# A change to a kernel

A Trainium2 kernel in raw Bass. Each change is traced through the code before it is run; then its result is given, and at the end why.

## The inputs

From the reference program:

~~~python
kernel_name = 'mk_seq_postln_d2_jaxref_r8_bca8c4'
~~~

The reference program's inputs, by name, type and shape:

~~~text
L0_attn_x: float32 [4, 1024, 256]
L0_attn_W_in: float32 [256, 1216]
L0_attn_W_out: float32 [512, 256]
L0_attn_dt_bias: float32 [64]
L0_attn_A_log: float32 [64]
L0_attn_D_param: float32 [64]
L0_attn_B_bias: float32 [64, 64]
L0_attn_C_bias: float32 [64, 64]
L0_attn_rope_freqs: float32 [64, 32]
L0_attn_norm_w: float32 [512]
L0_ffn_gate_weight: float32 [8, 256]
L0_ffn_gate_lora_A: float32 [16, 256]
L0_ffn_gate_lora_B: float32 [8, 16]
L0_ffn_gate_up_proj: float32 [8, 256, 256]
L0_ffn_down_proj: float32 [8, 128, 256]
L0_ffn_gup_lora_A: float32 [8, 16, 256]
L0_ffn_gup_lora_B: float32 [8, 256, 16]
L0_ffn_down_lora_A: float32 [8, 16, 128]
L0_ffn_down_lora_B: float32 [8, 256, 16]
L1_attn_w_qkv: float32 [256, 384]
L1_attn_k_pos: float32 [8, 16, 8]
L1_attn_v_pos: float32 [8, 16, 8]
L1_attn_k_cw1: float32 [128, 128]
L1_attn_k_cb1: float32 [128]
L1_attn_k_cw2: float32 [128, 8]
L1_attn_k_cb2: float32 [8]
L1_attn_v_cw1: float32 [128, 128]
L1_attn_v_cb1: float32 [128]
L1_attn_v_cw2: float32 [128, 8]
L1_attn_v_cb2: float32 [8]
L1_attn_mem_ck: float32 [8, 1, 8]
L1_attn_mem_cv: float32 [8, 1, 8]
L1_attn_w_gate: float32 [256, 96]
L1_attn_b_gate: float32 [96]
L1_attn_w_out: float32 [256, 256]
L1_ffn_ln1_w: float32 [256]
L1_ffn_ln2_w: float32 [256]
L1_ffn_kv_d_w: float32 [256, 64]
L1_ffn_q_d_w: float32 [256, 64]
L1_ffn_k_u_w: float32 [64, 128]
L1_ffn_v_u_w: float32 [64, 256]
L1_ffn_q_u_w: float32 [64, 128]
L1_ffn_rope_k_w: float32 [256, 128]
L1_ffn_rope_q_w: float32 [64, 128]
L1_ffn_o_w: float32 [256, 256]
L1_ffn_sh_gate: float32 [256, 128]
L1_ffn_sh_up: float32 [256, 128]
L1_ffn_sh_down: float32 [128, 256]
L1_ffn_r_gate: float32 [7, 256, 128]
L1_ffn_r_up: float32 [7, 256, 128]
L1_ffn_r_down: float32 [7, 128, 256]
L1_ffn_router_w: float32 [256, 7]
L1_ffn_router_b: float32 [7]
~~~

## The kernel

This version passes the check below. Parts that the changes do not touch are left out, as marked.

~~~python
from contextlib import ExitStack, contextmanager
import numpy as np
import concourse.bass as bass
from concourse import mybir
ALU = mybir.AluOpType
ACT = mybir.ActivationFunctionType
AX = mybir.AxisListType.X
F32 = mybir.dt.float32
BF16 = mybir.dt.bfloat16
U32 = mybir.dt.uint32
P = 128
BATCH, T, D = 4, 1024, 256
NT = T // P
KD = D // P
LN_EPS = 1e-5
class Cursor:
    def __init__(self, eng, sem):
        self.eng, self.sem, self.base, self.n = eng, sem, 0, 0
    def next(self, k=1):
        self.n += k
        return self.base + self.n
# ... lines 22 to 29 left out
def loop(eng, count, *cursors):
    outer = [(c.base, c.n) for c, _ in cursors]
    with eng.Fori(0, count) as i:
        for (c, per), (base, n) in zip(cursors, outer):
            c.base, c.n = base + n + i * per, 0
        yield i
        for k, (c, per) in enumerate(cursors):
            assert c.n == per, f"cursor {k} ({c.sem}): {c.n} signals in an iteration, not {per}"
    for (c, per), (base, n) in zip(cursors, outer):
        c.base, c.n = base, n + count * per
def moe_stage(nc, x_in, res_in, x_out, router, gate_up, down, lora=None, rms_w=None, router_b=None):
    E, I, R = 8, 128, 16
# ... lines 42 to 48 left out
        def sb(name, shape, dt=F32):
            return ctx.enter_context(nc.sbuf_tensor(name, shape, dt))
# ... lines 51 to 58 left out
        ident = sb(tag + "ident", [P, P])
# ... lines 60 to 87 left out
        ps = [ctx.enter_context(nc.psum_tensor(tag + f"ps{i}", [P, 512], F32)) for i in range(8)]
        s_apart = sem(tag + "apart")
# ... lines 90 to 455 left out
FAR = -1e15
# ... lines 457 to 463 stand in the diff
    def __init__(self, nc, ctx, tag, rows, qk_rows, dv, window, masks):
        def sb(name, shape, dt=F32):
            return ctx.enter_context(nc.sbuf_tensor(tag + name, shape, dt))
        self.R, self.RW, self.DV, self.window = rows, qk_rows, dv, window
        self.qst = [sb(f"qst{i}", [P, NT, P], BF16) for i in range(2)]
        self.kst = [sb(f"kst{i}", [P, NT, P], BF16) for i in range(2)]
        self.QT = [sb(f"QT{i}", [P, T], BF16) for i in range(2)]
        self.KT = [sb(f"KT{i}", [P, T], BF16) for i in range(2)]
        self.V = sb("V", [P, NT, masks["heads"], dv + 1])
        self.PT = sb("PT", [P, 36, P])
        self.nb = 2 if window else 1
        self.mp = sb("mp", [P, 2, self.nb, NT])
        self.nm = sb("nm", [P, self.nb, NT])
        self.rem = sb("rem", [P, self.nb, NT])
# ... lines 478 to 498 stand in the diff
        self.pe.sem_inc(self.s["apart"], 1)
        for n, (st, rows) in enumerate(((self.qst, self.R), (self.kst, self.R))):
            self.pe.wait_ge(self.s["turn_copied"], self.pc["turn_copied"].next())
            out = self.ps[n].bitcast_bf16
            for c in range(NT):
                mm = pe.transpose(out[0:rows, c * P:(c + 1) * P], st[q][:, c, 0:rows], self.ident[:, :])
            mm.then_inc(self.s["turned"], 1)
    def pe_maxT(self):
        self.pe.wait_ge(self.s["max_split"], self.pc["max_split"].next())
        self.pe.sem_inc(self.s["apart"], 1)
# ... lines 509 to 602 stand in the diff
            self.act.wait_ge(self.s["ST_ready"], self.ac["ST_ready"].next())
            act.activation(self.PT[:, o:o + tn, :], self.ps[5 + n % 2].f32[:, 0:tn * P], ACT.Exp)\
               .then_inc(self.s["P_ready"], 1)
            n += 1
        if self.window:
            for j2 in range(0, NT, 2):
                w = 4 if j2 + 2 < NT else 3
                self.act.wait_ge(self.s["ST_ready"], self.ac["ST_ready"].next())
                act.activation(self.PW[:, j2:j2 + 2, :, :].rearrange("p a e t -> p (a e) t")[:, 0:w, :],
                               self.ps[5 + n % 2].f32[:, 0:w * P], ACT.Exp).then_inc(self.s["P_ready"], 1)
# ... lines 613 to 626 stand in the diff
        dve, own = self.dve, self.own
        n = 0
        for i, k0, kn, part in causal_scores():
            self.dve.wait_ge(self.s["S_ready"], self.dc["S_ready"].next())
            ins = dve.tensor_reduce(self.mp[:, part, 0, i:i + 1], self.ps[3 + n % 2].f32[:, 0:kn * P], AX, ALU.max)
            ins.then_inc(self.s["S_taken"], 1)
# ... lines 633 to 641 left out
        dve.tensor_tensor(self.nm[:, :, :], self.mp[:, 0, :, :], self.mp[:, 1, :, :], ALU.max).then_inc(self.s["own_dve"], 1)
        dve.wait_ge(self.s["own_dve"], own.next())
        dve.tensor_scalar(self.mb[:, 0, :, :], self.nm[:, :, :], -1.0, None, ALU.mult).then_inc(self.s["own_dve"], 1)
# ... lines 645 to 648 left out
        dve.tensor_copy(self.mb[:, 1, :, :], self.rem[:, :, :]).then_inc(self.s["own_dve"], 1)
        dve.wait_ge(self.s["own_dve"], own.next())
        dve.sem_inc(self.s["max_split"], 1)
    def dve_maxT(self):
        self.dve.wait_ge(self.s["maxT_ready"], self.dc["maxT_ready"].next())
        src = self.ps[2].bitcast_bf16[0:self.MR, 0:P].rearrange("r (o t) -> r o t", o=1).broadcast_to([self.MR, NT, P])
        for n in range(self.nb):
# ... lines 656 to 671 stand in the diff
        self.f32 = t
# ... lines 673 to 684 left out
def attention_constants(pool, own, ident, identf, ones, rowmask, mask, nb):
    W = 64
    pool.memset(identf[:, :], 0.0).then_inc(own.sem, 1)
    pool.wait_ge(own.sem, own.next())
    pool.affine_select(out=identf[:, :], in_=identf[:, :], compare_op=ALU.not_equal,
                       fill=1.0, base=0, pattern=[[-1, P]], channel_multiplier=1).then_inc(own.sem, 1)
# ... lines 691 to 704 stand in the diff
        pool.wait_ge(own.sem, own.next())
    pool.memset(ones[:, :], 1.0).then_inc(own.sem, 1)
    pool.wait_ge(own.sem, own.next())
    for n in range(nb):
        pool.memset(rowmask[n][:, :, :], 0.0).then_inc(own.sem, 1)
        pool.wait_ge(own.sem, own.next())
        for part in range(2):
# ... lines 712 to 715 left out
def ssd_stage(nc, x_in, x_out, w):
    H, N, HD, J = 64, 64, 8, 32
# ... lines 718 to 725 left out
    with ExitStack() as ctx:
        def sb(name, shape, dt=F32):
            return ctx.enter_context(nc.sbuf_tensor("s_" + name, shape, dt))
# ... lines 729 to 740 left out
        E = [sb(f"E{i}", [P, T]) for i in range(2)]
# ... lines 742 to 747 left out
        ones = sb("ones", [H, 1])
# ... lines 749 to 765 left out
        ident = sb("ident", [P, P])
# ... lines 767 to 774 left out
        sel = [[sb(f"sel{i}{h}", [H, P]) for h in range(2)] for i in range(2)]
# ... lines 776 to 791 left out
        ps = [ctx.enter_context(nc.psum_tensor(f"s_ps{i}", [P, 512], F32)) for i in range(8)]
# ... lines 793 to 819 left out
                    sp.sem_inc(s["apart"], 1)
                    sp.dma_start(o_v[b], xin[:, :, :]).then_inc(s["stored"], 16)
                    sp.wait_ge(s["stored"], stored.next(16))
                    sp.sem_inc(s["apart"], 1)
# ... lines 824 to 1158 left out
                    dve.tensor_reduce(par[:, hh, 0:1], idp[:, hh:H:2], AX, ALU.add).then_inc(s["own_dve"], 1)
                    dve.wait_ge(s["own_dve"], own.next())
                dve.tensor_copy(par[:, :, 1:N], par[:, :, 0:1].broadcast_to([H, 2, N - 1])).then_inc(s["own_dve"], 1)
# ... lines 1162 to 1213 left out
                    dve.tensor_scalar(laT, dtT[:, :], negA[:, 0:1], None, ALU.mult).then_inc(s["own_dve"], 1)
                    dve.wait_ge(s["own_dve"], own.next())
                    dve.tensor_tensor_scan(LT[:, :], cmask[:, :], laT, 0.0, ALU.mult, ALU.add).then_inc(s["own_dve"], 1)
# ... lines 1217 to 1239 left out
                    dve.tensor_scalar(nL[:, :, :], Ltok[:, :, :], -1.0, None, ALU.mult).then_inc(s["own_dve"], 1)
# ... lines 1241 to 1275 left out
                            dve.sem_inc(s["S_ready"], 1)
# ... lines 1277 to 1302 left out
                    dve.tensor_tensor(Y[:, :, :], Y[:, :, :], Z[:, :, :], ALU.mult).then_inc(s["own_dve"], 1)
# ... lines 1304 to 1331 left out
def nsa_stage(nc, x_in, x_out, kv_rows, w):
    NH, KV, G, DH = 32, 8, 4, 8
# ... lines 1334 to 1340 left out
    with ExitStack() as ctx:
        def sb(name, shape, dt=F32):
            return ctx.enter_context(nc.sbuf_tensor("n_" + name, shape, dt))
        ident = sb("ident", [P, P], BF16)
        identf = sb("identf", [P, P])
        ones = sb("ones", [4 * NT, P], BF16)
        rowmask = [sb(f"rowmask{n}", [4 * NT, NT, P], BF16) for n in range(2)]
# ... lines 1348 to 1354 stand in the diff
        QTf = sb("QTf", [P, KD, T])
# ... lines 1356 to 1409 left out
        apart = A.s["apart"]
        x_v = x_in.rearrange("(b c p) d -> b p c d", p=P, c=NT)
        o_v = x_out.rearrange("(b c p) d -> b p c d", p=P, c=NT)
        NPIECE = len(causal_probs()) + NT // 2
        def cur(eng, *which):
            return [Cursor(eng, s[n]) for n in which]
        with nc.Block() as block:
# ... lines 1417 to 1443 left out
            def _(pool):
# ... lines 1445 to 1481 left out
                    pool.tensor_copy(A.kst[q][:, :, NB:], ownb[:, :, :]).then_inc(A.s["own_pool"], 1)
# ... lines 1483 to 1487 left out
                def stage(kv, g, q):
                    def qpart(x):
                        return x[:, :, bass.ds(kv * G * DH + g * DH, DH)].rearrange("p c (o d) -> p c o d", o=1)
                    def kpart(x):
                        return x[:, :, bass.ds(kv * DH, DH)].rearrange("p c (o d) -> p c o d", o=1)
                    qs = A.qst[q][:, :, 0:6 * DH].rearrange("p c (a d) -> p c a d", d=DH)
                    ks = A.kst[q][:, :, 0:6 * DH].rearrange("p c (a d) -> p c a d", d=DH)
                    for a in range(3):
                        pool.tensor_copy(qs[:, :, a:a + 1, :], qpart(Qp[a]))
                    for a in range(2):
                        pool.tensor_copy(qs[:, :, 3 + a:4 + a, :], qpart(Qp[a]))
                    pool.tensor_copy(qs[:, :, 5:6, :], qpart(Qp[0]))
                    pool.tensor_copy(ks[:, :, 0:3, :], kpart(Kp[0]).broadcast_to([P, NT, 3, DH]))
                    pool.tensor_copy(ks[:, :, 3:5, :], kpart(Kp[1]).broadcast_to([P, NT, 2, DH]))
                    pool.tensor_copy(ks[:, :, 5:6, :], kpart(Kp[2]))
                    pool.tensor_copy(A.qst[q][:, :, NB:].rearrange("p c (o j) -> p c o j", o=1),
                                     MS[:, :, bass.ds(kv, 1), :]).then_inc(A.s["staged"], 1)
                with loop(pool, BATCH, (split, 1), (tc, 2 * NH)) as b:
# ... lines 1506 to 1519 stand in the diff
            @block.tensor
            def _(pe):
                A.pe_cursors(pe)
                pc = A.pc
# ... lines 1524 to 1528 left out
                with loop(pe, BATCH, (xl, 16), (trc, 4), (tokt, 8), (qTc, 4), (kvl, 1), (kbt, 1), (hidd, 2), (ckt, 1),
# ... lines 1530 to 1536 stand in the diff
                        for c in range(4):
                            mm = pe.transpose(ps[j].f32[:, c * P:(c + 1) * P], xin[:, h * 4 + c, k * P:(k + 1) * P],
                                              identf[:, :])
# ... lines 1540 to 1575 left out
                    for hk in range(2):
                        with loop(pe, G, (cst, 8), (cexp, 1), (ptc, 8), (oct_, 1)) as hm:
# ... lines 1578 to 1586 left out
                            for c in range(NT):
# ... lines 1588 to 1592 left out
                                pe.wait_ge(s["pt_copied"], ((b * KV + hk * G + hm) * 8 + c + 1) + 2)
                                for g in range(G):
                                    o = (c * G + g) * DH
                                    mm = pe.matmul(ps[4].f32[:, o:o + DH], PCT[c % 2][:, g, :],
                                                   CV[:, bass.ds(hk * G + hm, 1), :], start=True, stop=True)
# ... lines 1598 to 1619 stand in the diff
                    for j in range(4):
# ... lines 1621 to 1634 left out
            def _(act):
# ... lines 1636 to 1642 left out
                with loop(act, BATCH, (tr, 4), (qTr, 4), (hidr, 2), (csub, KV), (isub, KV), (ptr, 8 * KV), (graw, 1),
# ... lines 1644 to 1659 left out
                    with loop(act, KV, (csub, 1), (isub, 1), (ptr, 8)):
                        act.wait_ge(s["c_sub"], csub.next())
                        act.activation(PC, PC, ACT.Exp).then_inc(s["c_exp"], 1)
                        for c in range(NT):
                            if c == 1:
                                act.wait_ge(s["i_sub"], isub.next())
                                act.activation(imp[:, :, :], imp[:, :, :], ACT.Exp, scale=0.25).then_inc(s["i_exp"], 1)
# ... lines 1667 to 1681 stand in the diff
                        act.copy(OT[:, k, h * 512:(h + 1) * 512], ps[j].f32[:, :]).then_inc(s["OT_copied"], 1)
# ... lines 1683 to 1685 left out
            def _(dve):
                A.dve_cursors(dve)
                dc, own = A.dc, A.own
# ... lines 1689 to 1700 left out
                dve.sem_inc(s["oc_taken"], 1)
# ... lines 1702 to 1708 stand in the diff
                        bank = ps[4 + c % 2].f32
                        dve.tensor_scalar(QKV[:, c, 0:QW], bank[:, 0:QW], SCALE, None, ALU.mult)
                        dve.tensor_copy(QKV[:, c, QW:], bank[:, QW:QW + 2 * DK])
# ... lines 1712 to 1729 left out
                        dve.tensor_tensor(t0, x2, si, ALU.mult).then_inc(A.s["own_dve"], 1)
                        dve.wait_ge(A.s["own_dve"], own.next())
                        dve.tensor_tensor(o1, o1, t0, ALU.subtract).then_inc(A.s["own_dve"], 1)
                        dve.wait_ge(A.s["own_dve"], own.next())
                        dve.tensor_tensor(o2, x2, co, ALU.mult)
                        dve.tensor_tensor(t1, x1, si, ALU.mult).then_inc(A.s["own_dve"], 1)
                        dve.wait_ge(A.s["own_dve"], own.next())
                        dve.tensor_tensor(o2, o2, t1, ALU.add).then_inc(A.s["own_dve"], 1)
# ... lines 1738 to 1761 left out
                    with loop(dve, KV, (csr, 8), (cstk, 8), (cexp, 1), (iexp, 1), (ocr, 1), (own, 16)) as kv:
# ... lines 1763 to 1771 left out
                        dve.tensor_reduce(cmx[:, :, :], CS, AX, ALU.max).then_inc(A.s["own_dve"], 1)
# ... lines 1773 to 1779 left out
                        dve.tensor_reduce(m2[:, :, :], imp[:, :, :], AX, ALU.max).then_inc(A.s["own_dve"], 1)
# ... lines 1781 to 1784 left out
                        dve.tensor_reduce(rc[:, :, :], PC, AX, ALU.add).then_inc(A.s["own_dve"], 1)
# ... lines 1786 to 1789 left out
                        dve.tensor_reduce(ri[:, :, :], imp[:, :, :], AX, ALU.add).then_inc(A.s["own_dve"], 1)
# ... lines 1791 to 1806 left out
                        dve.tensor_scalar(mr[:, :, :], mr[:, :, :], 0.0, None, ALU.is_lt).then_inc(A.s["own_dve"], 1)
# ... lines 1808 to 1817 left out
                        dve.tensor_scalar(MS[:, :, bass.ds(kv, 1), :].rearrange("p c o j -> p c (o j)"),
                                          val[:, :, :], -1.0, -FAR, ALU.add, ALU.mult).then_inc(A.s["own_dve"], 1)
                        dve.wait_ge(A.s["own_dve"], own.next())
                        dve.wait_ge(s["oc_ready"], ocr.next())
                        dve.tensor_tensor(Oc[:, :, bass.ds(kv * G * DH, G * DH)].rearrange("p c (g d) -> p c g d", g=G),
                                          ps[4].f32[:, 0:NT * G * DH].rearrange("p (c g d) -> p c g d", c=NT, g=G),
                                          rc[:, :, :].rearrange("p (c g) o -> p c g o", g=G).broadcast_to([P, NT, G, DH]),
# ... lines 1825 to 1838 stand in the diff
                    dve.wait_ge(A.s["PV_taken"], (b + 1) * NH + 1)
# ... lines 1840 to 1844 left out
                    dve.tensor_tensor(Oc[:, :, :], Oc[:, :, :], Of[:, :, :], ALU.add).then_inc(A.s["own_dve"], 1)
# ... lines 1846 to 1873 left out
def mla_stage(nc, x_in, h_out, r_out, w):
    NH, HD, RD, LAT = 16, 16, 8, 64
    with ExitStack() as ctx:
        def sb(name, shape, dt=F32):
            return ctx.enter_context(nc.sbuf_tensor("a_" + name, shape, dt))
# ... lines 1879 to 1898 left out
        ident = sb("ident", [P, P], BF16)
        identf = sb("identf", [P, P])
        ones = sb("ones", [2 * NT, P], BF16)
        rowmask = [sb("rowmask", [2 * NT, NT, P], BF16)]
# ... lines 1903 to 1909 stand in the diff
        apart = A.s["apart"]
# ... lines 1911 to 1913 left out
        NPIECE = len(causal_probs())
        def cur(eng, *which):
            return [Cursor(eng, s[n]) for n in which]
        with nc.Block() as block:
# ... lines 1918 to 1940 left out
            def _(pool):
# ... lines 1942 to 1951 left out
                def stage(h, q):
                    def part(x):
                        return x[:, :, bass.ds(h * HD, HD)].rearrange("p c (o d) -> p c o d", o=1)
                    qs = A.qst[q][:, :, 0:96].rearrange("p c (a d) -> p c a d", d=HD)
                    ks = A.kst[q][:, :, 0:96].rearrange("p c (a d) -> p c a d", d=HD)
                    for a in range(3):
                        pool.tensor_copy(qs[:, :, a:a + 1, :], part(Qp[a]))
                    for a in range(2):
                        pool.tensor_copy(qs[:, :, 3 + a:4 + a, :], part(Qp[a]))
                    pool.tensor_copy(qs[:, :, 5:6, :], part(Qp[0]))
                    pool.tensor_copy(ks[:, :, 0:3, :], part(Kp[0]).broadcast_to([P, NT, 3, HD]))
                    pool.tensor_copy(ks[:, :, 3:5, :], part(Kp[1]).broadcast_to([P, NT, 2, HD]))
                    pool.tensor_copy(ks[:, :, 5:6, :], part(Kp[2])).then_inc(A.s["staged"], 1)
                with loop(pool, BATCH, (split, 1), (tc, 2 * NH)) as b:
# ... lines 1966 to 1977 stand in the diff
            @block.tensor
            def _(pe):
# ... lines 1980 to 1984 left out
                pc = A.pc
# ... lines 1986 to 1992 stand in the diff
                        for c in range(4):
                            mm = pe.transpose(ps[j].f32[:, c * P:(c + 1) * P], xn[:, h * 4 + c, k * P:(k + 1) * P],
                                              identf[:, :])
# ... lines 1996 to 2003 left out
                    for c in range(NT):
# ... lines 2005 to 2012 left out
                                           start=(k == 0), stop=(k == KD - 1))
# ... lines 2014 to 2033 stand in the diff
# ... lines 2034 to 2048 left out
            def _(act):
                A.act_cursors(act)
                ac = A.ac
                sm, tr, latr, OTr = cur(act, "sum", "transposed", "lat_ready", "OT_ready")
                act.wait_ge(s["const"], 1)
                with loop(act, BATCH, (sm, 1), (tr, 4), (latr, 2), (OTr, 4), (ac["turned"], 2 * NH),
# ... lines 2055 to 2058 left out
                    for j in range(4):
                        k, h = j // 2, j % 2
                        act.wait_ge(s["transposed"], tr.next())
                        act.copy(xnT[:, k, h * 512:(h + 1) * 512], ps[j].f32[:, :]).then_inc(s["xT_copied"], 1)
# ... lines 2063 to 2077 stand in the diff
                        act.copy(OT[:, k, h * 512:(h + 1) * 512], ps[j].f32[:, :]).then_inc(s["OT_copied"], 1)
            @block.vector
            def _(dve):
                A.dve_cursors(dve)
                dc, own = A.dc, A.own
                xl, root, tokr, outr = cur(dve, "x_loaded", "root", "tok_ready", "out_ready")
# ... lines 2084 to 2090 stand in the diff
                    dve.wait_ge(A.s["own_dve"], own.next())
                    dve.tensor_reduce(ss[:, :, :], O[:, :, :], AX, ALU.add).then_inc(s["sum"], 1)
                    dve.wait_ge(s["root"], root.next())
                    dve.reciprocal(rs[:, :, :], rs[:, :, :]).then_inc(A.s["own_dve"], 1)
# ... lines 2095 to 2100 left out
                    for c in range(NT):
                        o = 3 * (c % 2)
                        dve.wait_ge(s["tok_ready"], tokr.next())
                        def heads(bank, lo, n):
# ... lines 2105 to 2121 left out
                        dve.tensor_tensor(tmp[:, 1, :, :, :], x2, si, ALU.mult).then_inc(A.s["own_dve"], 1)
                        dve.wait_ge(A.s["own_dve"], own.next())
                        dve.tensor_tensor(x1, x1, co, ALU.mult).then_inc(A.s["own_dve"], 1)
                        dve.wait_ge(A.s["own_dve"], own.next())
                        dve.tensor_tensor(x2, x2, co, ALU.mult).then_inc(A.s["own_dve"], 1)
                        dve.wait_ge(A.s["own_dve"], own.next())
                        dve.tensor_tensor(x1, x1, tmp[:, 1, :, :, :], ALU.subtract).then_inc(A.s["own_dve"], 1)
                        dve.wait_ge(A.s["own_dve"], own.next())
                        dve.tensor_tensor(x2, x2, tmp[:, 0, :, :, :], ALU.add).then_inc(A.s["own_dve"], 1)
# ... lines 2131 to 2134 left out
                    for X, parts in ((Q, Qp), (K, Kp)):
                        split3(own, dve, [a[:, :, :] for a in parts], O[:, :, :],
# ... lines 2137 to 2150 stand in the diff
                        if c % 2 == 0:
# ... lines 2152 to 2223 left out
~~~

## The check

Each version is built for the chip and then run in the instruction-level simulator with its race detector on. The run must end, and the outputs must be finite and agree with the reference within bounds. A version can fail by a data race, a semaphore race, a deadlock, NaN or inf, wrong values, a read of memory that it has not written, or a refusal by the build. The simulator fills memory that was never written with NaN and refuses most reads of bytes that still belong to an earlier tile.

## Change 1, to the kernel above

~~~diff
--- before.py
+++ after.py
@@ -457,7 +457,7 @@
 def causal_scores():
     return [(i, 4 * part, min(i + 1 - 4 * part, 4), part) for i in range(NT) for part in range(i // 4 + 1)]
 def causal_probs():
-    return [(j, t0, min(NT - t0, 4)) for j in range(NT) for t0 in range(j, NT, 4)]
+    return [(j, max(j, 4 * h), 4 * h + 4 - max(j, 4 * h)) for j in range(NT) for h in range(j // 4, 2)]
 def causal_block(j, i):
     return sum(NT - a for a in range(j)) + i - j
 class Attention:
@@ -478,21 +478,25 @@
         self.mb = sb("mb", [P, 2, self.nb, NT], BF16)
         self.MR = 2 * self.nb * NT
         self.Mt = [sb(f"Mt{i}", [self.MR, NT, P], BF16) for i in range(self.nb)]
+        self.Vst = [sb(f"Vst{i}", [P, NT, dv + 1]) for i in range(2)]
+        self.OR = (self.nb - 1) * 64 + 32 + dv + 1
+        self.Orows = sb("Orows", [self.OR, 512])
         self.rden = sb("rden", [P, self.nb, NT, 1])
         if window:
             self.PW = sb("PW", [P, NT, 2, P])
         self.ident = masks["ident"]
+        self.identf = masks["identf"]
         self.ones = masks["ones"]
         self.rowmask = masks["rowmask"]
         self.mask = masks["mask"]
         self.ps = masks["ps"]
         names = ("staged turned turn_copied max_split maxT_ready Mt_ready S_ready S_taken ST_ready "
-                 "P_ready PV_ready PV_taken own_dve own_act own_pool apart").split()
+                 "P_ready PV_ready PV_copied out_turned PV_taken own_dve own_act own_pool apart").split()
         self.s = stage_semaphores(nc, ctx, tag, names)
     def pe_cursors(self, pe):
         self.pe = pe
         self.pc = {n: Cursor(pe, self.s[n]) for n in
-                   ("staged", "turn_copied", "max_split", "Mt_ready", "S_taken", "P_ready", "PV_taken")}
+                   ("staged", "turn_copied", "max_split", "Mt_ready", "S_taken", "P_ready", "PV_taken", "PV_copied")}
     def pe_turn(self, q):
         pe = self.pe
         self.pe.wait_ge(self.s["staged"], self.pc["staged"].next())
@@ -509,94 +513,120 @@
         self.pe.transpose(self.ps[2].bitcast_bf16[0:self.MR, 0:P],
                           self.mb[:, :, :, :].rearrange("p a b c -> p (a b c)"),
                           self.ident[:, :]).then_inc(self.s["maxT_ready"], 1)
-    def pe_scores(self, q, copied):
-        pe, R, RW = self.pe, self.R, self.RW
-        QT, KT, mask, ident = self.QT[q], self.KT[q], self.mask, self.ident
-        pe.wait_ge(self.s["turn_copied"], copied)
-        n = 0
-        for i, k0, kn, part in causal_scores():
-            bank = self.ps[3 + n % 2].f32
-            n += 1
-            self.pe.wait_ge(self.s["S_taken"], self.pc["S_taken"].next())
+    def pe_score_pieces(self):
+        return len(causal_scores()) + (NT // 2 if self.window else 0)
+    def pe_scores_piece(self, q, n):
+        pe, QT, KT, mask, ident = self.pe, self.QT[q], self.KT[q], self.mask, self.ident
+        bank = self.ps[3 + n % 2].f32
+        pe.wait_ge(self.s["S_taken"], self.pc["S_taken"].next())
+        causal = causal_scores()
+        if n < len(causal):
+            i, k0, kn, part = causal[n]
             diag = k0 + kn - 1 == i
-            mm = pe.matmul(bank[:, 0:kn * P], QT[0:R, i * P:(i + 1) * P], KT[0:R, k0 * P:(k0 + kn) * P],
+            mm = pe.matmul(bank[:, 0:kn * P], QT[0:self.R, i * P:(i + 1) * P], KT[0:self.R, k0 * P:(k0 + kn) * P],
                            start=True, stop=not diag)
             if diag:
                 mm = pe.matmul(bank[:, (kn - 1) * P:kn * P], ident[:, :], mask[:, 0, :], start=False, stop=True)
-            mm.then_inc(self.s["S_ready"], 1)
-        if self.window:
-            for i2 in range(0, NT, 2):
-                bank = self.ps[3 + n % 2].f32
-                n += 1
-                self.pe.wait_ge(self.s["S_taken"], self.pc["S_taken"].next())
-                for a in range(2):
-                    i = i2 + a
-                    k0 = max(i - 1, 0)
-                    for e, kt in enumerate((k0, i)):
-                        pe.matmul(bank[:, (2 * a + e) * P:(2 * a + e + 1) * P], QT[0:RW, i * P:(i + 1) * P],
-                                  KT[0:RW, kt * P:(kt + 1) * P], start=True, stop=False)
-                        mm = pe.matmul(bank[:, (2 * a + e) * P:(2 * a + e + 1) * P], ident[:, :],
-                                       mask[:, (4 if i == 0 else 2) if e == 0 else 5, :], start=False, stop=True)
-                mm.then_inc(self.s["S_ready"], 1)
-    def pe_probs(self, q):
-        pe, R, RW = self.pe, self.R, self.RW
-        QT, KT, mask, ident = self.QT[q], self.KT[q], self.mask, self.ident
-        self.pe.wait_ge(self.s["Mt_ready"], self.pc["Mt_ready"].next())
-        n = 0
-        for j, t0, tn in causal_probs():
-            bank = self.ps[5 + n % 2].f32
-            n += 1
-            self.pe.wait_ge(self.s["P_ready"], self.pc["P_ready"].next())
-            pe.matmul(bank[:, 0:tn * P], KT[0:R, j * P:(j + 1) * P], QT[0:R, t0 * P:(t0 + tn) * P],
+        else:
+            for a in range(2):
+                i = 2 * (n - len(causal)) + a
+                queries = QT[0:self.RW, i * P:(i + 1) * P]
+                if i == 0:
+                    for e in range(2):
+                        out = bank[:, e * P:(e + 1) * P]
+                        pe.matmul(out, queries, KT[0:self.RW, 0:P], start=True, stop=False)
+                        mm = pe.matmul(out, ident[:, :], mask[:, 6 - e, :], start=False, stop=True)
+                else:
+                    out = bank[:, 2 * a * P:2 * (a + 1) * P]
+                    pe.matmul(out, queries, KT[0:self.RW, (i - 1) * P:(i + 1) * P], start=True, stop=False)
+                    mm = pe.matmul(out, ident[:, :], mask[:, 4:6, :], start=False, stop=True)
+        mm.then_inc(self.s["S_ready"], 1)
+    def pe_scores(self, q, copied):
+        self.pe.wait_ge(self.s["turn_copied"], copied)
+        for n in range(self.pe_score_pieces()):
+            self.pe_scores_piece(q, n)
+    def pe_probs_piece(self, q, n):
+        pe, QT, KT, mask, ident = self.pe, self.QT[q], self.KT[q], self.mask, self.ident
+        bank = self.ps[5 + n % 2].f32
+        pe.wait_ge(self.s["P_ready"], self.pc["P_ready"].next())
+        causal = causal_probs()
+        if n < len(causal):
+            j, t0, tn = causal[n]
+            out = bank[:, 0:tn * P]
+            pe.matmul(out, KT[0:self.R, j * P:(j + 1) * P], QT[0:self.R, t0 * P:(t0 + tn) * P],
                       start=True, stop=False)
-            mm = pe.matmul(bank[:, 0:tn * P], self.ones[:, :], self.Mt[0][:, t0:t0 + tn, :],
-                           start=False, stop=t0 != j)
+            mm = pe.matmul(out, self.ones[:, :], self.Mt[0][:, t0:t0 + tn, :], start=False, stop=t0 != j)
             if t0 == j:
                 mm = pe.matmul(bank[:, 0:P], ident[:, :], mask[:, 1, :], start=False, stop=True)
-            mm.then_inc(self.s["ST_ready"], 1)
-        if self.window:
-            for j2 in range(0, NT, 2):
-                bank = self.ps[5 + n % 2].f32
-                n += 1
-                self.pe.wait_ge(self.s["P_ready"], self.pc["P_ready"].next())
-                for a in range(2):
-                    j = j2 + a
-                    for e in range(2):
-                        i = j + e
-                        if i == NT:
-                            continue
-                        out = bank[:, (2 * a + e) * P:(2 * a + e + 1) * P]
-                        pe.matmul(out, KT[0:RW, j * P:(j + 1) * P], QT[0:RW, i * P:(i + 1) * P], start=True, stop=False)
-                        pe.matmul(out, self.ones[:, :], self.Mt[1][:, i, :], start=False, stop=False)
-                        mm = pe.matmul(out, ident[:, :], mask[:, 3 if e else 6, :], start=False, stop=True)
-                mm.then_inc(self.s["ST_ready"], 1)
-    def pe_values(self, v, probs):
+        else:
+            for a in range(2):
+                j = 2 * (n - len(causal)) + a
+                w = min(NT - j, 2)
+                out = bank[:, 2 * a * P:(2 * a + w) * P]
+                pe.matmul(out, KT[0:self.RW, j * P:(j + 1) * P], QT[0:self.RW, j * P:(j + w) * P],
+                          start=True, stop=False)
+                pe.matmul(out, self.ones[:, :], self.Mt[1][:, j:j + w, :], start=False, stop=False)
+                mm = pe.matmul(out, ident[:, :], mask[:, 2:2 + w, :], start=False, stop=True)
+        mm.then_inc(self.s["ST_ready"], 1)
+    def pe_values_piece(self, q, n):
+        pe, W = self.pe, self.DV + 1
+        causal = causal_probs()
+        bank = self.ps[7].f32
+        if n < len(causal):
+            j, t0, tn = causal[n]
+            h, c = t0 // 4, t0 % 4
+            o = causal_block(j, t0)
+            mm = pe.matmul(bank[32 * h:32 * h + W, c * P:(c + tn) * P], self.Vst[q][:, j, :], self.PT[:, o:o + tn, :],
+                           start=j == 0, stop=j == 4 * h + 3)
+        else:
+            for j in (2 * (n - len(causal)), 2 * (n - len(causal)) + 1):
+                r, c = 64 + 32 * (j // 4), j % 4
+                mm = pe.matmul(bank[r:r + W, c * P:(c + 1) * P], self.Vst[q][:, j, :], self.PW[:, j, 0, :],
+                               start=True, stop=j == 0)
+                if j > 0:
+                    mm = pe.matmul(bank[r:r + W, c * P:(c + 1) * P], self.Vst[q][:, j - 1, :], self.PW[:, j - 1, 1, :],
+                                   start=False, stop=True)
+        return mm
+    def pe_head(self, q, more, copied, probs):
+        pe, LAG = self.pe, 4
+        N = self.pe_score_pieces()
+        pe.wait_ge(self.s["Mt_ready"], self.pc["Mt_ready"].next())
+        for n in range(N):
+            self.pe_probs_piece(q, n)
+            if more:
+                if n == 0:
+                    pe.wait_ge(self.s["turn_copied"], copied)
+                self.pe_scores_piece(1 - q, n)
+            if n == LAG:
+                pe.wait_ge(self.s["PV_taken"], self.pc["PV_taken"].next())
+            if n >= LAG:
+                self.pe_values_piece(q, n - LAG)
+        for n in range(N - LAG, N):
+            if n == N - 2:
+                pe.wait_ge(self.s["P_ready"], probs)
+            mm = self.pe_values_piece(q, n)
+        mm.then_inc(self.s["PV_ready"], 1)
+    def pe_output(self):
         pe = self.pe
-        pe.wait_ge(self.s["P_ready"], probs)
-        self.pe.wait_ge(self.s["PV_taken"], self.pc["PV_taken"].next())
-        W = self.DV + 1
-        for i in range(NT):
-            for j in range(i + 1):
-                mm = pe.matmul(self.ps[7].f32[:, i * W:(i + 1) * W], self.PT[:, causal_block(j, i), :], v(j),
-                               start=(j == 0), stop=(j == i))
-        if self.window:
-            for i in range(NT):
-                o = 256 + i * W
-                for j in range(max(i - 1, 0), i + 1):
-                    mm = pe.matmul(self.ps[7].f32[:, o:o + W], self.PW[:, j, i - j, :], v(j),
-                                   start=(j == max(i - 1, 0)), stop=(j == i))
-        mm.then_inc(self.s["PV_ready"], 1)
+        pe.wait_ge(self.s["PV_copied"], self.pc["PV_copied"].next())
+        pe.sem_inc(self.s["apart"], 1)
+        for c in range(4):
+            mm = pe.transpose(self.ps[7].f32[:, c * P:c * P + self.OR], self.Orows[:, c * P:(c + 1) * P],
+                              self.identf[0:self.OR, 0:self.OR])
+        mm.then_inc(self.s["out_turned"], 1)
     def act_cursors(self, act):
         self.act = act
         self.ac = {n: Cursor(act, self.s[n]) for n in ("turned", "ST_ready", "PV_ready")}
-    def act_turn(self, q):
+    def act_turn(self, q, v):
+        self.act.copy(self.Vst[q][:, :, :].rearrange("p c (o d) -> p c o d", o=1), v)
         for n, dst in enumerate((self.QT[q], self.KT[q])):
             self.act.wait_ge(self.s["turned"], self.ac["turned"].next())
             self.act.copy(dst[0:self.R, :], self.ps[n].bitcast_bf16[0:self.R, :]).then_inc(self.s["turn_copied"], 1)
+    def act_output(self):
+        self.act.wait_ge(self.s["PV_ready"], self.ac["PV_ready"].next())
+        self.act.copy(self.Orows[:, :], self.ps[7].f32[0:self.OR, :]).then_inc(self.s["PV_copied"], 1)
     def act_exps(self):
         act = self.act
-        self.act.wait_ge(self.s["PV_ready"], self.ac["PV_ready"].next())
-        self.act.sem_inc(self.s["apart"], 1)
         n = 0
         for j, t0, tn in causal_probs():
             o = causal_block(j, t0)
@@ -613,14 +643,12 @@
                 n += 1
     def dve_cursors(self, dve):
         self.dve = dve
-        self.dc = {n: Cursor(dve, self.s[n]) for n in ("S_ready", "S_taken", "maxT_ready", "PV_ready")}
+        self.dc = {n: Cursor(dve, self.s[n]) for n in ("S_ready", "S_taken", "maxT_ready", "out_turned")}
         self.own = Cursor(dve, self.s["own_dve"])
         dve.sem_inc(self.s["turn_copied"], 2)
         dve.sem_inc(self.s["S_taken"], 2)
         dve.sem_inc(self.s["P_ready"], 2)
-        dve.sem_inc(self.s["PV_taken"], 1)
-        dve.sem_inc(self.s["PV_ready"], 1)
-        self.dc["PV_ready"].n += 1
+        dve.memset(self.ps[7].f32[:, :], 0.0).then_inc(self.s["PV_taken"], 1)
         self.dc["S_taken"].n += 2
     OWN_HEAD = 5
     def dve_maxima(self):
@@ -656,16 +684,16 @@
             ins = self.dve.tensor_tensor(self.Mt[n][:, :, :], self.rowmask[n], src, ALU.mult)
         ins.then_inc(self.s["Mt_ready"], 1)
     def dve_output(self, outs):
-        self.dve.wait_ge(self.s["PV_ready"], self.dc["PV_ready"].next())
-        W = self.DV + 1
-        views = [self.ps[7].f32[:, 256 * n:256 * n + NT * W].rearrange("p (c w) -> p c w", w=W) for n in range(self.nb)]
+        self.dve.wait_ge(self.s["out_turned"], self.dc["out_turned"].next())
+        views = [self.ps[7].f32[:, :].rearrange("p (c n h w) -> p n h c w", c=4, n=2, h=2)[:, n] for n in range(self.nb)]
+        rden = [self.rden[:, n, :, :].rearrange("p (h c) o -> p h c o", h=2) for n in range(self.nb)]
         for n in range(self.nb):
-            ins = self.dve.reciprocal(self.rden[:, n, :, :], views[n][:, :, self.DV:W])
+            ins = self.dve.reciprocal(rden[n], views[n][:, :, :, self.DV:self.DV + 1])
         ins.then_inc(self.s["own_dve"], 1)
         self.dve.wait_ge(self.s["own_dve"], self.own.next())
         for n in range(self.nb):
-            ins = self.dve.tensor_tensor(outs(n), views[n][:, :, 0:self.DV],
-                                         self.rden[:, n, :, :].broadcast_to([P, NT, self.DV]), ALU.mult)
+            ins = self.dve.tensor_tensor(outs(n).rearrange("p (h c) d -> p h c d", h=2), views[n][:, :, :, 0:self.DV],
+                                         rden[n].broadcast_to([P, 2, 4, self.DV]), ALU.mult)
         ins.then_inc(self.s["PV_taken"], 1)
 class Bank:
     def __init__(self, t):
@@ -691,14 +719,12 @@
     pool.wait_ge(own.sem, own.next())
     pool.tensor_copy(ident[:, :], identf[:, :]).then_inc(own.sem, 1)
     pool.wait_ge(own.sem, own.next())
-    pool.memset(mask[:, 0:4, :], 0.0).then_inc(own.sem, 1)
+    pool.memset(mask[:, 0:6, :], 0.0).then_inc(own.sem, 1)
     pool.wait_ge(own.sem, own.next())
-    pool.memset(mask[:, 4, :], FAR).then_inc(own.sem, 1)
+    pool.memset(mask[:, 6, :], FAR).then_inc(own.sem, 1)
     pool.wait_ge(own.sem, own.next())
-    pool.memset(mask[:, 5:7, :], 0.0).then_inc(own.sem, 1)
-    pool.wait_ge(own.sem, own.next())
-    sel = [(0, 0, -1, 1), (1, 0, 1, -1), (2, -W, 1, -1), (3, -W, -1, 1), (5, 0, -1, 1), (5, W, 1, -1),
-           (6, 0, 1, -1), (6, W, -1, 1)]
+    sel = [(0, 0, -1, 1), (1, 0, 1, -1), (4, -W, 1, -1), (3, -W, -1, 1), (5, 0, -1, 1), (5, W, 1, -1),
+           (2, 0, 1, -1), (2, W, -1, 1)]
     for m, base, step, mult in sel:
         pool.affine_select(out=mask[:, m, :], in_=mask[:, m, :], compare_op=ALU.is_ge, fill=FAR,
                            base=base, pattern=[[step, P]], channel_multiplier=mult).then_inc(own.sem, 1)
@@ -1348,7 +1374,7 @@
         mask = sb("mask", [P, 7, P], BF16)
         ps = [Bank(ctx.enter_context(nc.psum_tensor(f"n_ps{i}", [P, 512], F32))) for i in range(8)]
         A = Attention(nc, ctx, "n_", P, 6 * DH, DH, True,
-                      dict(ident=ident, ones=ones, rowmask=[m[:, :, :] for m in rowmask], mask=mask, ps=ps, heads=KV))
+                      dict(ident=ident, identf=identf, ones=ones, rowmask=[m[:, :, :] for m in rowmask], mask=mask, ps=ps, heads=KV))
         xin = sb("xin", [P, NT, D])
         QKV = sb("QKV", [P, NT, QW + 2 * DK])
         GT = sb("GT", [P, NT, NH, 3])
@@ -1506,14 +1532,15 @@
                     pool.wait_ge(s["split"], split.next())
                     pool.sem_inc(apart, 1)
                     stage(0, 0, 0)
+                    stage(0, 1, 1)
                     def group(kv, last):
                         for g in range(G):
                             pool.wait_ge(A.s["turned"], tc.next(2))
                             pool.sem_inc(apart, 1)
-                            if g < G - 1:
-                                stage(kv, g + 1, (g + 1) % 2)
+                            if g < G - 2:
+                                stage(kv, g + 2, g % 2)
                             elif not last:
-                                stage(kv + 1, 0, 0)
+                                stage(kv + 1, g + 2 - G, g % 2)
                     with loop(pool, KV - 1, (tc, 2 * G)) as kv:
                         group(kv, False)
                     group(KV - 1, True)
@@ -1530,7 +1557,7 @@
                           (cst, 8 * KV), (cexp, KV), (ptc, 8 * KV), (oct_, KV), (mixed, 1), (OTc, 4), (outt, 4),
                           (pc["staged"], NH), (pc["turn_copied"], 2 * NH), (pc["max_split"], NH),
                           (pc["Mt_ready"], NH), (pc["S_taken"], NPIECE * NH), (pc["P_ready"], NPIECE * NH),
-                          (pc["PV_taken"], NH)) as b:
+                          (pc["PV_taken"], NH), (pc["PV_copied"], NH)) as b:
                     pe.wait_ge(s["x_loaded"], xl.next(16))
                     for j in range(4):
                         k, h = j // 2, j % 2
@@ -1598,22 +1625,23 @@
                             mm.then_inc(s["oc_ready"], 1)
                     pe.wait_ge(s["oc_taken"], (b + 1) * KV + 1)
                     A.pe_turn(0)
+                    A.pe_turn(1)
                     A.pe_scores(0, b * 2 * NH + 2 + 2)
+                    A.pe_maxT()
                     def group(kv, last):
                         for g in range(G):
                             q = g % 2
                             n = kv * G + g
                             more = not (last and g == G - 1)
+                            A.pe_head(q, more, (b * NH + n + 2) * 2 + 2, (b * NH + n + 1) * NPIECE + 2)
+                            if not (last and g >= G - 2):
+                                A.pe_turn(q)
                             if more:
-                                A.pe_turn(1 - q)
-                            A.pe_maxT()
-                            A.pe_probs(q)
-                            if more:
-                                A.pe_scores(1 - q, (b * NH + n + 2) * 2 + 2)
-                            A.pe_values(lambda j: A.V[:, j, bass.ds(kv, 1), :], (b * NH + n + 1) * NPIECE + 2)
+                                A.pe_maxT()
+                            A.pe_output()
                     with loop(pe, KV - 1, (pc["staged"], G), (pc["turn_copied"], 2 * G), (pc["max_split"], G),
                               (pc["Mt_ready"], G), (pc["S_taken"], NPIECE * G), (pc["P_ready"], NPIECE * G),
-                              (pc["PV_taken"], G)) as kv:
+                              (pc["PV_taken"], G), (pc["PV_copied"], G)) as kv:
                         group(kv, False)
                     group(KV - 1, True)
                     pe.wait_ge(s["mixed"], mixed.next())
@@ -1667,15 +1695,19 @@
                             act.wait_ge(s["pt_ready"], ptr.next())
                             act.copy(PCT[c % 2][:, :, :], ps[2 + c % 2].f32[0:NJ, :].rearrange("p (g t) -> p g t", g=G))\
                                .then_inc(s["pt_copied"], 1)
-                    A.act_turn(0)
-                    def group(last):
+                    A.act_turn(0, A.V[:, :, 0:1, :])
+                    A.act_turn(1, A.V[:, :, 0:1, :])
+                    def group(kv, last):
                         for g in range(G):
-                            if not (last and g == G - 1):
-                                A.act_turn(1 - g % 2)
                             A.act_exps()
-                    with loop(act, KV - 1, (ac["turned"], 2 * G), (ac["ST_ready"], NPIECE * G), (ac["PV_ready"], G)):
-                        group(False)
-                    group(True)
+                            A.act_output()
+                            if g < G - 2:
+                                A.act_turn(g % 2, A.V[:, :, bass.ds(kv, 1), :])
+                            elif not last:
+                                A.act_turn(g % 2, A.V[:, :, bass.ds(kv + 1, 1), :])
+                    with loop(act, KV - 1, (ac["turned"], 2 * G), (ac["ST_ready"], NPIECE * G), (ac["PV_ready"], G)) as kv:
+                        group(kv, False)
+                    group(KV - 1, True)
                     for j in range(4):
                         k, h = j // 2, j % 2
                         act.wait_ge(s["OT_ready"], OTr.next())
@@ -1702,7 +1734,7 @@
                 with loop(dve, BATCH, (xl, 16), (tokr, 8), (kvl, 16), (kbr, 1), (ckr, 1), (csr, 8 * KV),
                           (cstk, 8 * KV), (cexp, KV), (iexp, KV), (ocr, KV), (gr, 1), (outr, 4), (std, 1),
                           (dc["S_ready"], NPIECE * NH), (dc["S_taken"], NPIECE * NH), (dc["maxT_ready"], NH),
-                          (dc["PV_ready"], NH), (own, A.OWN_HEAD * NH + 25 + 16 * KV)) as b:
+                          (dc["out_turned"], NH), (own, A.OWN_HEAD * NH + 25 + 16 * KV)) as b:
                     dve.wait_ge(s["x_loaded"], xl.next(16))
                     for c in range(NT):
                         dve.wait_ge(s["tok_ready"], tokr.next())
@@ -1825,14 +1857,15 @@
                                           ALU.mult).then_inc(s["oc_taken"], 1)
                     dve.sem_inc(s["split"], 1)
                     A.dve_maxima()
+                    A.dve_maxT()
                     def group(kv, last):
                         for g in range(G):
-                            A.dve_maxT()
                             if not (last and g == G - 1):
                                 A.dve_maxima()
+                                A.dve_maxT()
                             A.dve_output(lambda n: (Of, Ow)[n][:, :, bass.ds(kv * G * DH + g * DH, DH)])
                     with loop(dve, KV - 1, (dc["S_ready"], NPIECE * G), (dc["S_taken"], NPIECE * G),
-                              (dc["maxT_ready"], G), (dc["PV_ready"], G), (own, A.OWN_HEAD * G)) as kv:
+                              (dc["maxT_ready"], G), (dc["out_turned"], G), (own, A.OWN_HEAD * G)) as kv:
                         group(kv, False)
                     group(KV - 1, True)
                     dve.wait_ge(s["gate_ready"], gr.next())
@@ -1903,7 +1936,7 @@
         mask = sb("mask", [P, 7, P], BF16)
         ps = [Bank(ctx.enter_context(nc.psum_tensor(f"a_ps{i}", [P, 512], F32))) for i in range(8)]
         A = Attention(nc, ctx, "a_", 96, 96, HD, False,
-                      dict(ident=ident, ones=ones, rowmask=[m[:, :, :] for m in rowmask], mask=mask, ps=ps, heads=NH))
+                      dict(ident=ident, identf=identf, ones=ones, rowmask=[m[:, :, :] for m in rowmask], mask=mask, ps=ps, heads=NH))
         names = ("const cdma x_loaded sum root normed transposed xT_copied lat_ready lat_copied tok_ready tok_taken "
                  "split OT_ready OT_copied out_ready out_taken h_ready r_ready stored_h stored_r ones_set").split()
         s = stage_semaphores(nc, ctx, "a_", names)
@@ -1966,12 +1999,13 @@
                     pool.wait_ge(s["split"], split.next())
                     pool.sem_inc(apart, 1)
                     stage(0, 0)
+                    stage(1, 1)
                     def two_heads(h0, last):
                         for q in range(2):
                             pool.wait_ge(A.s["turned"], tc.next(2))
                             pool.sem_inc(apart, 1)
-                            if not (last and q):
-                                stage(h0 + q + 1, 1 - q)
+                            if not last:
+                                stage(h0 + q + 2, q)
                     with loop(pool, NH // 2 - 1, (tc, 4)) as h2:
                         two_heads(h2 * 2, False)
                     two_heads(NH - 2, True)
@@ -1986,7 +2020,7 @@
                 with loop(pe, BATCH, (nrm, 1), (trc, 4), (latc, 2), (tokt, 8), (OTc, 4), (outt, 4),
                           (pc["staged"], NH), (pc["turn_copied"], 2 * NH), (pc["max_split"], NH),
                           (pc["Mt_ready"], NH), (pc["S_taken"], NPIECE * NH), (pc["P_ready"], NPIECE * NH),
-                          (pc["PV_taken"], NH)) as b:
+                          (pc["PV_taken"], NH), (pc["PV_copied"], NH)) as b:
                     pe.wait_ge(s["normed"], nrm.next())
                     for j in range(4):
                         k, h = j // 2, j % 2
@@ -2014,20 +2048,21 @@
                         mm.then_inc(s["tok_ready"], 1)
                     pe.wait_ge(s["tok_taken"], tokt.next(2))
                     A.pe_turn(0)
+                    A.pe_turn(1)
                     A.pe_scores(0, b * 2 * NH + 2 + 2)
+                    A.pe_maxT()
                     def two_heads(h0, last):
                         for q in range(2):
                             more = not (last and q)
+                            A.pe_head(q, more, (b * NH + h0 + q + 2) * 2 + 2, (b * NH + h0 + q + 1) * NPIECE + 2)
+                            if not last:
+                                A.pe_turn(q)
                             if more:
-                                A.pe_turn(1 - q)
-                            A.pe_maxT()
-                            A.pe_probs(q)
-                            if more:
-                                A.pe_scores(1 - q, (b * NH + h0 + q + 2) * 2 + 2)
-                            A.pe_values(lambda j: A.V[:, j, bass.ds(h0 + q, 1), :], (b * NH + h0 + q + 1) * NPIECE + 2)
+                                A.pe_maxT()
+                            A.pe_output()
                     with loop(pe, NH // 2 - 1, (pc["staged"], 2), (pc["turn_copied"], 4), (pc["max_split"], 2),
                               (pc["Mt_ready"], 2), (pc["S_taken"], NPIECE * 2), (pc["P_ready"], NPIECE * 2),
-                              (pc["PV_taken"], 2)) as h2:
+                              (pc["PV_taken"], 2), (pc["PV_copied"], 2)) as h2:
                         two_heads(h2 * 2, False)
                     two_heads(NH - 2, True)
                     pe.wait_ge(A.s["PV_taken"], (b + 1) * NH + 1)
@@ -2063,15 +2098,17 @@
                     for h in range(2):
                         act.wait_ge(s["lat_ready"], latr.next())
                         act.copy(KQ[:, h * 512:(h + 1) * 512], ps[h].f32[:, :]).then_inc(s["lat_copied"], 1)
-                    A.act_turn(0)
-                    def two_heads(last):
+                    A.act_turn(0, A.V[:, :, 0:1, :])
+                    A.act_turn(1, A.V[:, :, 1:2, :])
+                    def two_heads(h0, last):
                         for q in range(2):
-                            if not (last and q):
-                                A.act_turn(1 - q)
                             A.act_exps()
-                    with loop(act, NH // 2 - 1, (ac["turned"], 4), (ac["ST_ready"], NPIECE * 2), (ac["PV_ready"], 2)):
-                        two_heads(False)
-                    two_heads(True)
+                            A.act_output()
+                            if not last:
+                                A.act_turn(q, A.V[:, :, bass.ds(h0 + q + 2, 1), :])
+                    with loop(act, NH // 2 - 1, (ac["turned"], 4), (ac["ST_ready"], NPIECE * 2), (ac["PV_ready"], 2)) as h2:
+                        two_heads(h2 * 2, False)
+                    two_heads(NH - 2, True)
                     for j in range(4):
                         k, h = j // 2, j % 2
                         act.wait_ge(s["OT_ready"], OTr.next())
@@ -2084,7 +2121,7 @@
                 dve.wait_ge(s["const"], 1)
                 dve.wait_ge(s["cdma"], 10 * 16)
                 with loop(dve, BATCH, (xl, 16), (root, 1), (tokr, 8), (outr, 4), (dc["S_ready"], NPIECE * NH),
-                          (dc["S_taken"], NPIECE * NH), (dc["maxT_ready"], NH), (dc["PV_ready"], NH),
+                          (dc["S_taken"], NPIECE * NH), (dc["maxT_ready"], NH), (dc["out_turned"], NH),
                           (own, A.OWN_HEAD * NH + 26)) as b:
                     dve.wait_ge(s["x_loaded"], xl.next(16))
                     dve.tensor_tensor(O[:, :, :], xin[:, :, :], xin[:, :, :], ALU.mult).then_inc(A.s["own_dve"], 1)
@@ -2137,14 +2174,15 @@
                                X[:, :, :, :].rearrange("p c h d -> p c (h d)"))
                     dve.sem_inc(s["split"], 1)
                     A.dve_maxima()
+                    A.dve_maxT()
                     def two_heads(h0, last):
                         for q in range(2):
-                            A.dve_maxT()
                             if not (last and q):
                                 A.dve_maxima()
+                                A.dve_maxT()
                             A.dve_output(lambda n: O[:, :, bass.ds((h0 + q) * HD, HD)])
                     with loop(dve, NH // 2 - 1, (dc["S_ready"], NPIECE * 2), (dc["S_taken"], NPIECE * 2),
-                              (dc["maxT_ready"], 2), (dc["PV_ready"], 2), (own, A.OWN_HEAD * 2)) as h2:
+                              (dc["maxT_ready"], 2), (dc["out_turned"], 2), (own, A.OWN_HEAD * 2)) as h2:
                         two_heads(h2 * 2, False)
                     two_heads(NH - 2, True)
                     for c in range(NT):
~~~

### Trace

1. The hunks in order.
   - `causal_probs`: pieces cut at halves of 4 query blocks.
   - `Attention.__init__`: adds `Vst[2]`, `Orows` and `OR`, the semaphores `PV_copied` and `out_turned`, and `identf`.
   - PE methods: scores, probs and values become pieces. `pe_head` interleaves them with LAG 4. Values go transposed into `ps[7]`. `pe_output` turns `Orows` back into `ps[7]`.
   - ACT methods: `act_turn` also copies V into `Vst[q]`; `act_output` copies `ps[7]` into `Orows`; the `PV_ready` wait leaves `act_exps`.
   - DVE: memset of `ps[7]`; `dve_output` waits on `out_turned` and uses new views.
   - `attention_constants`: mask slots 2, 4, 6 reassigned.
   - NSA and MLA: pool stages two heads ahead; PE, ACT and DVE loops reordered, with loop counts changed.

2. Piece counts. New `causal_probs` gives two pieces for j=0..3 and one for j=4..7, 12 in all. The old form also gave 12. `causal_scores` gives 4 + 8 = 12. NSA adds 4, so NPIECE is 16 there and 12 in MLA, equal to `pe_score_pieces()`. Does a `PT` run stay contiguous? j=1, h=0 has t0=1, tn=3, o=`causal_block(1,1)`=8, slots 8..10; h=1 has o=11, tn=4, slots 11..14. The counts and slots agree.

3. Probabilities before values. DVE puts 2 into `P_ready`, and the cursor asks 1 for piece 0. So probs piece n waits until exp n-2 is done. At n=4, values piece 0 follows, with exps through 2 done; at n=N-1, values piece N-5. In the tail, N-4 and N-3 are covered by the last probs wait, and `if n == N - 2: pe.wait_ge(self.s["P_ready"], probs)` covers the rest. Window piece 12 reads `PW[:, 0..1]`; a later piece reads `PW[:, j - 1, 1, :]` from itself or the piece before. Closed.

4. Accumulation in bank 7. For h=0 the first matmul j=0 covers all 512 columns of rows 0..W with start; j=1..3 cover shrinking tails. For h=1, j=0..7 act in rows 32 upward. Window groups lie in quadrants 64 and 96; each group opens and ends before the next starts. The Trainium skill's PSUM page says that `first_mm` clears bits per bank × quadrant and leaves data alone, so the finished columns survive. W is 9 or 17, below 32, so quadrants do not mix.

5. Unwritten rows of bank 7. ACT reads rows 0..OR, 105 in NSA and 49 in MLA, though matmuls write only 9 or 17 of each 32. `dve.memset(self.ps[7].f32[:, :], 0.0).then_inc(self.s["PV_taken"], 1)` fills them, and PE waits for `PV_taken` before values. Later heads find finite transposed leftovers there, which land in unread columns. Whether an omitted phase uses bank 7 before that wait is not printed.

6. Output chain. PE `PV_ready`, then ACT copy with `PV_copied`, then four transposes with `out_turned`, then DVE reads and `PV_taken`. The next head's values wait on `PV_taken`. Can `Orows` be overwritten while PE reads it? ACT's next copy waits for the next `PV_ready`, issued after these transposes; the Trainium skill's TensorE page says that matmuls complete in program order. The transpose output is [128, OR] at column c*128, and the view `(c n h w)` has w=32, matching offset 64n+32h. `PT` reuse is closed by `act_output` waiting for `PV_ready` before the next `act_exps`.

7. Staging and deadlock. Pool stages heads 0 and 1, then waits for `turned` of head n before staging n+2 into the same q. PE turns heads 0 and 1, scores 0, then `pe_head(0)` waits for copies of head 1: (0+0+2)*2+2 = 6 = 2 initial + 4. `pe_turn` for n+2 comes after `PV_ready` n, and ACT copies it after that. DVE does maxima n+1, maxT n+1, output n; PE supplies scores n+1, maxT n+1, output n in that order. Last head: no turn in the last two of the group in NSA (`g >= G - 2`), nor in the last two in MLA, on PE, ACT and pool alike. No cycle is found.

8. Masks. The diagonal slot 5 and the neighbour slot 4 are adjacent for `mask[:, 4:6, :]`; slots 2 and 3 serve the transposed window. Slot 6 holds FAR for block -1 at i=0: e=0 takes `mask[:, 6]`, e=1 takes `mask[:, 5]`. Consistent.

9. `Vst` as a new buffer. Is it overwritten while PE reads it? `act_turn(q)` for n+2 follows `act_output` of n, which waited for `PV_ready` n. That direction closes.

10. Is V written before ACT reads it? `act_turn` begins with `self.act.copy(self.Vst[q][:, :, :]..., v)`, and only then comes `self.act.wait_ge(self.s["turned"], ...)`. The wait that could imply finished tokens and staging stands after the read. So order must come from ACT's earlier waits.

11. MLA, batch 0. ACT's printed sequence is: four `transposed` waits with copies into `xnT`; two `lat_ready` waits with `act.copy(KQ[:, h * 512:(h + 1) * 512], ...).then_inc(s["lat_copied"], 1)`; then at once `A.act_turn(0, A.V[:, :, 0:1, :])`. ACT's own cursors are `"sum", "transposed", "lat_ready", "OT_ready"`, so it has none for `tok_ready`, `tok_taken` or `split`. The per-token products are made by PE later, in `for c in range(NT)` ending in `mm.then_inc(s["tok_ready"], 1)`, and DVE takes them after `dve.wait_ge(s["tok_ready"], tokr.next())`. The exact line storing V is left out, but the values come from this token phase, downstream of the latents, and ACT waits for nothing from it. Formerly V was read by PE inside values, after `staged`, hence after `split`.

12. Does another edge close it? `lat_ready` comes from PE before the token loop. `turned` would order the read through `staged` and `split`, but it follows the copy. The second call, `act_turn(1, A.V[:, :, 1:2, :])`, does follow `turned` waits of head 0, so it is ordered; only the first call is exposed. It recurs in each batch: ACT reads head 0's V while the token phase of that batch may write it.

13. NSA, the same call. ACT has passed `i_sub` and `c_sub` waits of all KV groups there, which come from the DVE loop after the token phase. If V is filled in that phase, as its place suggests, the read is ordered. The fill lines are left out, so no finding rests on NSA.

14. Weighing. The MLA copy of head 0's V is unordered with its token-phase writer on every schedule. The copied bytes may also be never-written NaN in batch 0, which would spread through `ps[7]` into O; that is a consequence seen later, or a refused read if the simulator objects at once. With the race detector on, the conflicting read and write of `A.V` between ACT and its writer is the expected first report. The forecast is a data race on V in the MLA stage.

Verdict before the run: it fails with a data race (chance of passing: 5 in 100).

### Result

The version read memory that it had not written, or went out of bounds.

~~~text
RuntimeError: Attempt to read data for sbuf tensor a_V (id: 218) accessed memory that's potentially conflicting with
  - n_Ow (line 1369, 
~~~

## Trying a fix

Steps 10 to 12 found this read of `A.V`. The message names its SBUF tensor, `a_V` (id 218), against bytes of `n_Ow` (line 1369); the rest is cut. The copy must follow a `turned` wait yet precede a `turn_copied` increment; the shared `act_turn` serves both stages.

~~~diff
--- before.py
+++ after.py
@@ -619,7 +619,8 @@
         self.ac = {n: Cursor(act, self.s[n]) for n in ("turned", "ST_ready", "PV_ready")}
     def act_turn(self, q, v):
-        self.act.copy(self.Vst[q][:, :, :].rearrange("p c (o d) -> p c o d", o=1), v)
         for n, dst in enumerate((self.QT[q], self.KT[q])):
             self.act.wait_ge(self.s["turned"], self.ac["turned"].next())
+            if n == 0:
+                self.act.copy(self.Vst[q][:, :, :].rearrange("p c (o d) -> p c o d", o=1), v)
             self.act.copy(dst[0:self.R, :], self.ps[n].bitcast_bf16[0:self.R, :]).then_inc(self.s["turn_copied"], 1)
     def act_output(self):
~~~

The first `turned` count follows `staged`, which follows `split` on the pool, so head 0's V should be complete before ACT reads it. Both `turn_copied` increments still come after the V copy, and no count changes. No new cycle arises, since `turned` never depends on `Vst`. The remaining risks are the left-out writer of V, possibly not ordered before `split`, and a second fault in the rearranged bank 7 traffic that the early stop hid. Chance of passing: 82 in 100.

The patched version passed the check.

The run confirms that moving the copy behind a `turned` wait cures the fault; nothing was run on a chip. It gives up the copy's head start over `turned`. Three claims are too strong. "must follow a `turned` wait" is not required: any wait on ACT that is downstream of V's fill would order the read, such as the head's first `ST_ready` wait. "yet precede a `turn_copied` increment" is not required: values also wait on `P_ready`, which ACT raises later. "`turned` never depends on `Vst`" fails for head n+2, whose `pe_turn` follows head n's values; no cycle results.

## Why change 1 failed

Engines are ordered only by semaphores, as the skill overview says, so a read needs a wait downstream of the fill. Before the change PE read V in `pe_values`, after its `staged` and `P_ready` waits. The new read on ACT stands ahead of the `turned` wait, so for head 0 in MLA nothing replaced them. The refusal of foreign bytes is the checker's rule. A chip could be harmed too: ACT could copy stale bytes into `Vst` as head 0's values. Not run on a chip.

The trace in hindsight. Steps 10 to 12 found the cause; step 14 went wrong on how it is reported. It assumed, without a check, that "the conflicting read and write of `A.V` between ACT and its writer is the expected first report". The read waits for nothing from the token phase, so that phase need not have written head 0 of V yet. The stage's buffers are taken with `ctx.enter_context(nc.sbuf_tensor(...))` under `with ExitStack() as ctx:`, so successive stages can reuse bytes, and the simulator "refuses most reads of bytes that still belong to an earlier tile". That pointed to a refused read, which step 14 named only in passing. Its guess that the bytes may be never-written NaN was also inexact: they had an earlier owner.

Step 13 leaves NSA open, fairly.

To carry over. When a read of a buffer is moved to another engine, or ahead of a wait on the same one, find what still orders it after the buffer's fill; if another engine does the fill, that is a wait on the reading engine that precedes the read and is downstream of the fill; if the first read comes before any fill of a buffer whose bytes an earlier stage used, expect the refused read before a race report.
